# A change to a kernel

A Trainium2 kernel in raw Bass. Each change is traced through the code before it is run; then its result is given, and at the end why.

## The inputs

From the reference program:

~~~python
kernel_name = 'mk_gnn_preln_d4_gnn_r8_69f7ee'
~~~

The reference program's inputs, by name, type and shape:

~~~text
x: float32 [12500, 64]
src: int32 [200000]
dst: int32 [200000]
edge_attr_16: float32 [200000, 16]
edge_type_8: int32 [200000]
edge_weight: float32 [200000]
edge_weight1: float32 [200000, 1]
node_type_4: int32 [12500]
L0_gnn_Wk: float32 [4, 64, 64]
L0_gnn_Wq: float32 [4, 64, 64]
L0_gnn_Wv: float32 [4, 64, 64]
L0_gnn_Wa: float32 [4, 64, 64]
L0_gnn_rel_att: float32 [4, 8, 16, 16]
L0_gnn_rel_msg: float32 [4, 8, 16, 16]
L0_gnn_rel_pri: float32 [4, 8]
L1_gnn_Wa: float32 [64, 64]
L1_gnn_att_w: float32 [128, 1]
L1_gnn_Wg: float32 [64, 64]
L1_gnn_gate_w: float32 [192, 1]
L2_gnn_coeff: float32 [64, 4]
L3_gnn_W1: float32 [144, 64]
L3_gnn_b1: float32 [64]
L3_gnn_W2: float32 [144, 64]
L3_gnn_b2: float32 [64]
L3_gnn_W3: float32 [144, 64]
L3_gnn_b3: float32 [64]
~~~

## The kernel

This version passes the check below. Parts that the changes do not touch are left out, as marked.

~~~python
from contextlib import ExitStack
import numpy as np
import concourse.bass as bass
from concourse import mybir
ALU = mybir.AluOpType
ACT = mybir.ActivationFunctionType
AX = mybir.AxisListType.X
F32 = mybir.dt.float32
BF16 = mybir.dt.bfloat16
F16 = mybir.dt.float16
I32 = mybir.dt.int32
U32 = mybir.dt.uint32
P = 128
N = 12500
E = 200000
D = 64
H = 4
HS = D // H
NT = 4
ET = 8
ED = 16
T = -(-N // P)
# ... lines 23 to 26 left out
J = -(-E // (P * C)) * C
NC = J // C
EP = P * J
# ... lines 30 to 34 left out
GRP = 14
assert T % GRP == 0
GROUPS = T // GRP
LNG = 8
LNGS = -(-T // LNG)
HOT = GROUPS * P
# ... lines 41 to 47 left out
BIG = 1e30
# ... lines 49 to 52 left out
G1 = 2 * D + 2
# ... lines 54 to 57 left out
BATCHES = -(-QUADS // BATCH)
ARENA = 25600
def wait(eng, sem, value):
    if isinstance(value, int) and value <= 0:
        return
    eng.wait_ge(sem, value)
    if not isinstance(value, int) and eng is CARRIER.get("sync"):
        eng.sem_inc(CARRIER["passed"], 1)
CARRIER = {}
def loop(eng, count, body):
    body(0)
    with eng.Fori(1, count) as i:
        body(i)
# ... lines 71 to 73 left out
def sl(i, scale, offset, size):
    start = i * scale + offset
    return slice(start, start + size) if isinstance(start, int) else bass.ds(start, size)
# ... lines 77 to 86 left out
    g.X = sb("X", [P, T, D])
    g.H = sb("Hn", [P, T, D])
    g.keep = sb("keep", [P, J])
# ... lines 90 to 92 left out
    g.spread = sb("spread", [P, J])
    g.first = sb("first", [P, 1], I32)
    g.first_s = sb("first_s", [P, 1], I32)
    g.fix = sb("fix", [P, 1], I32)
    g.start_i = sb("start_i", [P, T], I32)
    g.end_i = sb("end_i", [P, T], I32)
    g.deg = sb("deg", [P, T])
    g.onehot_type = sb("types", [P, T, NT])
    g.ident = sb("ident", [P, P])
# ... lines 102 to 109 left out
    g.W1 = sb("W1", [P, 132])
    g.w2row = sb("w2row", [P, D])
    g.a2row = sb("a2row", [P, D])
# ... lines 113 to 116 left out
    g.small = sb("small", [P, 8, T])
# ... lines 118 to 126 left out
    g.s_tab = dram("s_tab", [NP, 1])
    g.s_start = dram("s_start", [EP + NP, 1])
    g.tab0 = dram("tab0", [NP * ET, 2 * D])
    g.tab1 = dram("tab1", [NP, G1])
    g.tab3 = dram("tab3", [NP, D])
    g.rows0 = dram("rows0", [EP + P + 1, R0])
# ... lines 133 to 136 left out
def new_sem(nc, ctx, name):
    handle = ctx.enter_context(nc.semaphore(name))
    LAYER.append(handle)
    return handle
def pool_sem(g, name):
    return g.new_pool_sem(name)
# ... lines 143 to 145 left out
        def _(sp):
            for handle in LAYER:
                sp.sem_clear(handle)
    LAYER.clear()
LAYER = []
def view(g, at, *shape, dt=F32):
    n = int(np.prod(shape))
    if dt in (BF16, F16):
        ap = g.arena[:, at:at + -(-n // 2)].bitcast(dt)[:, 0:n]
        end = at + -(-n // 2)
    else:
        ap = g.arena[:, at:at + n]
        end = at + n
        if dt != F32:
            ap = ap.bitcast(dt)
    assert end <= ARENA, end
    if len(shape) == 2:
        ap = ap.rearrange("p (a b) -> p a b", b=shape[1])
    if len(shape) == 3:
        ap = ap.rearrange("p (a b c) -> p a b c", b=shape[1], c=shape[2])
    return ap, end
def halves(g):
    at = ARENA - J
    hi, at = view(g, at, J, dt=BF16)
    lo, at = view(g, at, J, dt=BF16)
# ... lines 171 to 173 left out
def load_phase(nc, ctx, g, a):
    sem = lambda n: new_sem(nc, ctx, "ld_" + n)
    s_pad, s_load, s_const, s_v, s_idx, s_zero = map(sem, ("pad", "load", "const", "v", "idx", "zero"))
    s_pe = sem("pe")
    at = 0
    dst, at = view(g, at, J, dt=I32)
    prev, at = view(g, at, J, dt=I32)
    et, at = view(g, at, J, dt=I32)
    src, idx8 = g.src[:, :], g.spread[:, :].bitcast(I32)
    zeros, at = view(g, at, J)
    ty, at = view(g, at, P, dt=I32)
    tyf, at = view(g, at, P)
    low, at = view(g, at, J, dt=I32)
    hi, lo = halves(g)
    att, at = view(g, at, ET, D)
    attT, at = view(g, at, ET, D)
    pri, at = view(g, at, ET)
    waT, at = view(g, at, 2 * D)
    iota_i, at = view(g, at, P, dt=I32)
    vecs, at = view(g, at, 8)
    a2cols, at = view(g, at, P)
    wraw, at = view(g, at, 2, D)
    nin = [0]
    with nc.psum_tensor("ld_att", [P, ET, D], F32) as ps_att, \
            nc.psum_tensor("ld_b", [P, ET, D], F32) as ps_b, \
            nc.psum_tensor("ld_w", [P, 512], F32) as ps_w, nc.Block() as block:
# ... lines 200 to 249 left out
        def _(act):
            act.wait_ge(s_pad, 1)
            n_zero = [0]
            def zero(out, in_):
                act.dma_start(out, in_).then_inc(s_zero, 16)
                n_zero[0] += 1
            zero(g.s_start[0:EP, :].rearrange("(p j) a -> p (j a)", p=P), zeros[:, 0:J])
            for rows, width in ((g.rows0, R0), (g.rows1, R1), (g.rows3, R3), (g.rows3b, D)):
                zero(rows[EP:EP + P, :], zeros[:, 0:width])
                zero(rows[EP + P:EP + P + 1, :], zeros[0:1, 0:width])
            act.wait_ge(s_zero, 16 * n_zero[0])
        @block.gpsimd
        def _(pool):
            pool.memset(g.ident[:, :], 0.0).then_inc(s_const, 1)
            pool.iota(iota_i, pattern=[[1, P]], base=0, channel_multiplier=0).then_inc(s_const, 1)
            pool.wait_ge(s_const, 2)
            pool.affine_select(out=g.ident[:, :], in_=g.ident[:, :], compare_op=ALU.not_equal, fill=1.0,
                               base=0, pattern=[[-1, P]], channel_multiplier=1).then_inc(s_const, 1)
# ... lines 268 to 367 left out
NORM_OPS = 8
def norm_buffers(g, at):
    xs, at = view(g, at, GRP, D)
    mean, at = view(g, at, GRP)
    var, at = view(g, at, GRP)
# ... lines 373 to 376 left out
    cols, full = sl(i, GRP, 0, GRP), [P, GRP, D]
# ... lines 378 to 398 left out
def scatter_starts(pool, g, rows, value, s_scat):
    for t in range(T):
        pool.indirect_dma_start(out=rows, out_offset=bass.IndirectOffsetOnAxis(ap=g.start_i[:, t:t + 1].bitcast(U32), axis=0),
                                in_=value(t), in_offset=None).then_inc(s_scat, 16)
def gather_ends(pool, g, rows, out, s_end, s_landed):
    def landed(step):
        pool.wait_ge(s_end[step % 2], 16 * GRP * (step // 2 + 1))
        pool.sem_inc(s_landed, 1)
    for step in range(T // GRP):
        for t in range(step * GRP, step * GRP + GRP):
            pool.indirect_dma_start(out=out(t), out_offset=None, in_=rows,
                                    in_offset=bass.IndirectOffsetOnAxis(ap=g.end_i[:, t:t + 1].bitcast(U32), axis=0))\
                .then_inc(s_end[step % 2], 16)
        if step:
            landed(step - 1)
    landed(T // GRP - 1)
def attention_nodes_phase(nc, ctx, g):
    sem = lambda n: new_sem(nc, ctx, "an_" + n)
    s_v, s_root, s_hm, s_tr, s_ht, s_kv, s_kvc, s_q, s_tab, s_tca, s_qdone, s_zero, s_blank = map(sem, (
        "v", "root", "masked", "turned", "turned_copied", "kv", "kv_copied", "q_copied", "tab", "tab_copied",
        "q_stored", "zeroed", "blank"))
    s_hot, s_cnt, s_pe, s_const, s_start, s_look, s_d = map(sem, (
        "hot", "cnt", "pe", "const", "starts", "ends_stored", "d"))
    s_lkd = pool_sem(g, "looked")
    s_scat = pool_sem(g, "scattered")
# ... lines 424 to 427 left out
    at = 0
    q, at = view(g, at, T, D)
    hm, at = view(g, at, GROUP, NT * D)
    ht, kv, tb = ([None] * 2 for _ in range(3))
    for b in range(2):
        ht[b], at = view(g, at, 2 * P)
        kv[b], at = view(g, at, P)
        tb[b], at = view(g, at, 2 * 512)
    zeros, at = view(g, at, C * D // 2)
    sq, _ = view(g, at, T, D)
# ... lines 438 to 444 left out
    tri, at = view(g, at, P)
    ones, at = view(g, at, P)
    node, at = view(g, at, T)
    node_i, at = view(g, at, T, dt=I32)
    part_i, at = view(g, at, 1, dt=I32)
    part, at = view(g, at, 1)
    look, at = view(g, at, 1, dt=I32)
    f, at = view(g, at, 8)
    assert at <= ARENA - J
    incl, tot, offs, start, has = (g.small[:, k, :] for k in range(3, 8))
    tab = g.tab0.rearrange("(t p e) c -> t p (e c)", p=P, e=ET)
    q_rows = g.q_start[0:EP, :].rearrange("(p c j) f -> p c (j f)", p=P, c=2 * NC)
    with ExitStack() as inner:
        bank = lambda n: inner.enter_context(nc.psum_tensor("an_" + n, [P, 512], F32))
        ps_c = bank("count")
        ps_t = bank("turn")
        ps_k = [bank(f"kv{b}") for b in range(2)]
        ps_b = [[bank(f"tab{b}{k}") for k in range(2)] for b in range(2)]
        block = inner.enter_context(nc.Block())
# ... lines 464 to 474 left out
            def body(i, n):
                wait(dve, s_tr, i * GROUP)
                v.tensor_tensor(hm[:, 0:n, :].rearrange("p a (k f) -> p a k f", k=NT),
                                g.H[:, sl(i, GROUP, 0, n), :].unsqueeze(2).to_broadcast([P, n, NT, D]),
                                g.onehot_type[:, sl(i, GROUP, 0, n), :].unsqueeze(3).to_broadcast([P, n, NT, D]),
                                ALU.mult).then_inc(s_hm, 1)
                for b in range(2):
                    wait(dve, s_cnt, i * 2 + (b - 1))
                    cols = sl(i, 2 * C, b * C, C)
                    v.tensor_tensor(hot_lo[b], g.iota_b[:, :].unsqueeze(1).to_broadcast([P, C, P]),
                                    lo[:, cols].unsqueeze(2).to_broadcast([P, C, P]), ALU.is_equal)
                    v.tensor_tensor(hot_hi[b], g.iota_b[:, 0:T].unsqueeze(1).to_broadcast([P, C, T]),
                                    hi[:, cols].unsqueeze(2).to_broadcast([P, C, T]), ALU.is_equal)\
                     .then_inc(s_hot, 1)
# ... lines 489 to 552 left out
            def body(i, n):
                for x in range(-2, n):
                    if x + 2 < n:
                        copy_turned(i, x + 2)
                    if 0 <= x + 1 < n:
                        copy_kv(i, x + 1)
                    if x >= 0:
                        copy_tab(i, x)
# ... lines 561 to 563 left out
            def turn(i, x):
                if x == 0:
                    pe.wait_ge(s_hm, i + 1)
                wait(pe, s_ht, i * GROUP + x)
                for k in range(2):
                    ins = nc.tensor.transpose(ps_t[:, k * P:k * P + P], hm[:, x, 2 * k * D:2 * k * D + 2 * D],
                                              g.ident[:, :])
                ins.then_inc(s_tr, 1)
# ... lines 572 to 615 left out
            def body(i, n):
                for k in range(4):
                    sp.dma_start(q_rows[:, sl(i, 4, k, 1), :].rearrange("p a n -> p (a n)"), zeros).then_inc(s_zero, 16)
                for x in range(n):
                    wait(sp, s_tca, i * GROUP + (x + 1))
                    sp.dma_start(tab[sl(i, GROUP, x, 1), :, :].rearrange("a p n -> (a p) n"), tb[x % 2])\
                      .then_inc(s_st[x % 2], 16)
# ... lines 623 to 664 left out
    for to, of in copies:
        ins = nc.scalar.copy(to, of)
    ins.then_inc(s_flags, 1)
def attention_edges_phase(nc, ctx, g):
    sem = lambda n: new_sem(nc, ctx, "ae_" + n)
    s_init, s_qe, s_prod, s_score, s_max, s_diff, s_args, s_exp, s_wtd, s_rows = map(sem, (
        "init", "q_spread", "products", "scores", "maxima", "diffs", "exp_args", "exps", "weighted",
        "rows"))
    s_qin, s_st = ([sem(n + str(b)) for b in range(2)] for n in ("q_in", "stored"))
    s_gath = [pool_sem(g, f"gathered{b}") for b in range(2)]
    s_first = pool_sem(g, "first")
    s_flags, s_den = sem("flags"), sem("weights")
    at = 0
# ... lines 678 to 682 left out
    a_, at = view(g, at, C, H)
    args_flat, at = view(g, at, 2 * C * H)
    args = args_flat.rearrange("p (a b h) -> p a b h", a=2, h=H)
    wts, at = view(g, at, C, H)
    q_rows = g.q_start[0:EP, :].rearrange("(p j) f -> p j f", p=P)
    with nc.psum_tensor("ae_keep", [P, J], F32) as keep, \
            nc.psum_tensor("ae_exps", [P, 2, C, H], F32) as exps, nc.Block() as block:
        decay, prob = exps[:, 0], exps[:, 1]
        @block.gpsimd
        def _(pool):
            pool.indirect_dma_start(out=qin[1][:, C - 1, :], out_offset=None, in_=g.q_tab,
                                    in_offset=bass.IndirectOffsetOnAxis(ap=g.first[:, 0:1].bitcast(U32), axis=0))\
                .then_inc(s_first, 16)
            gather_columns(pool, g.tab0, g.spread, kvr, s_gath, s_rows)
        @block.sync
        def _(sp):
            def body(i):
                for b in range(2):
                    wait(sp, s_qe, i * 2 + b)
                    wait(sp, s_prod, i * 2 + (b - 1))
                    sp.dma_start(qin[b], q_rows[:, sl(i, 2 * C, b * C, C), :]).then_inc(s_qin[b], 16)
            unroll(PAIRS, body)
            for b in range(2):
                wait(sp, s_st[b], 16 * PAIRS)
        @block.scalar
        def _(act):
            to_psum(nc, act, [(keep[:, :], g.keep[:, :])], s_flags)
            def body(i):
                for b in range(2):
                    act.wait_ge(s_args, i * 2 + (b + 1))
                    nc.scalar.activation(exps[:, :, :, :], args, ACT.Exp).then_inc(s_exp, 1)
                    nc.scalar.activation(wts, args[:, 1], ACT.Exp).then_inc(s_den, 1)
                    store_rows(act, i, b, g.rows0, R0, out, s_rows, s_st)
            unroll(PAIRS, body)
# ... lines 717 to 773 left out
def carry_phase(nc, ctx, g, tag, rows, width, last, soft, peak=None):
    sem = lambda n: new_sem(nc, ctx, tag + "_" + n)
    s_v, s_pe, s_a, s_put = map(sem, ("v", "pe", "a", "put"))
    s_row = pool_sem(g, "fixed_rows")
    at = ARENA - 13 * (P + 2)
    bufs = []
    for _ in range(11):
        x, at = view(g, at, P + 1)
        bufs.append(x)
    rep, carry_m, carry_s, decay, own, own_s, back_m, back_s, top, row_rep, peak_carry = bufs
    row, _ = view(g, ARENA - 13 * (P + 2) - 140, width)
    with nc.psum_tensor(tag + "_t", [P, 512], F32) as ps, nc.psum_tensor(tag + "_b", [P, 512], F32) as pb, \
            nc.Block() as block:
        first, count = soft[0:2]
        group2 = peak if soft and peak else None
        @block.gpsimd
        def _(pool):
            fix = bass.IndirectOffsetOnAxis(ap=g.fix[:, 0:1].bitcast(U32), axis=0)
            pool.indirect_dma_start(out=row, out_offset=None, in_=rows, in_offset=fix)\
                .then_inc(s_row, 16)
            pool.wait_ge(s_put, 1)
            pool.indirect_dma_start(out=rows, out_offset=fix, in_=row, in_offset=None).then_inc(s_row, 16)
            pool.wait_ge(s_row, 32)
# ... lines 797 to 805 left out
        def _(pe):
            nc.tensor.transpose(ps[0:count, 0:P], last[:, 0:count], g.ident[:, :])
            pe.wait_ge(s_v, 2)
            nc.tensor.transpose(ps[0:count, P:2 * P], rep[:, 0:count], g.ident[:, :])
            if group2:
                k0, k = group2
                nc.tensor.transpose(ps[0:k, 2 * P:3 * P], last[:, k0:k0 + k], g.ident[:, :]).then_inc(s_pe, 1)
            else:
                nc.tensor.transpose(ps[0:count, 2 * P:3 * P], last[:, 0:count], g.ident[:, :]).then_inc(s_pe, 1)
            pe.wait_ge(s_v, 9)
            nc.tensor.transpose(pb[:, 0:count], carry_m[0:count, 0:P], g.ident[0:count, 0:count])
            ins = nc.tensor.transpose(pb[:, P:P + count], carry_s[0:count, 0:P], g.ident[0:count, 0:count])
            if group2:
                ins = nc.tensor.transpose(pb[:, 2 * P:2 * P + k], peak_carry[0:k, 0:P], g.ident[0:k, 0:k])
            ins.then_inc(s_pe, 1)
        @block.scalar
        def _(act):
            act.wait_ge(s_v, 6)
            nc.scalar.activation(decay[0:count, 0:P], decay[0:count, 0:P], ACT.Exp)
            nc.scalar.activation(own[0:count, 0:P], own[0:count, 0:P], ACT.Exp).then_inc(s_a, 1)
            act.wait_ge(s_v, 12)
            nc.scalar.activation(back_m[:, 0:count], back_m[:, 0:count], ACT.Exp)
            nc.scalar.activation(row_rep[:, 0:count], row_rep[:, 0:count], ACT.Exp).then_inc(s_a, 1)
        @block.vector
        def _(dve):
# ... lines 831 to 836 left out
            v.tensor_tensor_scan(out=carry_m[0:count, 1:P + 1], data0=g.penT[0:count, :],
                                 data1=ps[0:count, P:2 * P], initial=-BIG, op0=ALU.add, op1=ALU.max)\
             .then_inc(s_v, 1)
            if group2:
                k = group2[1]
                v.tensor_tensor_scan(out=peak_carry[0:k, 1:P + 1], data0=g.penT[0:k, :],
                                     data1=ps[0:k, 2 * P:3 * P], initial=-BIG, op0=ALU.add, op1=ALU.max)
# ... lines 844 to 854 left out
            v.tensor_tensor_scan(out=carry_s[0:count, 1:P + 1], data0=decay[0:count, 0:P],
                                 data1=own_s[0:count, 0:P], initial=0.0, op0=ALU.mult, op1=ALU.add)\
# ... lines 857 to 866 left out
            dve.wait_ge(s_a, 2)
            v.tensor_tensor(row[:, 0:count], row[:, 0:count], row_rep[:, 0:count], ALU.mult)
            v.tensor_tensor(back_s[:, 0:count], pb[:, P:P + count], back_m[:, 0:count], ALU.mult).then_inc(s_v, 1)
            dve.wait_ge(s_v, 13)
            if group2:
# ... lines 872 to 900 stand in the diff
                dve.wait_ge(s_v, i * 3 + 2)
                v.tensor_tensor(msg.rearrange("p t (h d) -> p t h d", h=H),
# ... lines 903 to 931 stand in the diff
                for k in range(4):
# ... lines 933 to 942 stand in the diff
                            c = 2 * (x % 2) + k
                            ins = nc.tensor.matmul(ps_o[half][:, at_:at_ + D], ht[y % 2][:, c * P:c * P + P],
# ... lines 945 to 951 stand in the diff
        for y in range(n):
            act.wait_ge(s_tr, i * n + (y + 1))
            if not free:
                wait(act, s_mm, i * n + max(y - 1, 0))
            copy(y).then_inc(s_ht, 1)
        return
    def turn_next(y):
        if y == 0:
            pe.wait_ge(s_ready, i + 1)
        wait(pe, s_ht, i * n + max(y - 1, 0))
        turn(y).then_inc(s_tr, 1)
    turn_next(0)
    for y in range(n):
        if y + 1 < n:
# ... lines 966 to 1064 stand in the diff
        "init", "scores", "maxima", "diffs", "exp_args", "exps", "weighted", "rows"))
    s_st = [sem("stored" + str(b)) for b in range(2)]
    s_gath = [pool_sem(g, f"gathered{b}") for b in range(2)]
    at = 0
    rin, out = ([None] * 2 for _ in range(2))
    for b in range(2):
        rin[b], at = view(g, at, C, G1)
        out[b], at = view(g, at, C, R1)
    e, at = view(g, at, C)
    u, at = view(g, at, C)
    args, at = view(g, at, 2, C)
# ... lines 1076 to 1090 stand in the diff
        def _(act):
            to_psum(nc, act, [(pen[:, :], g.pen[:, :]), (more[:, 0:J], g.pre[:, :])], s_flags)
            def body(i):
                for b in range(2):
                    act.wait_ge(s_args, i * 2 + (b + 1))
                    nc.scalar.activation(exps, args, ACT.Exp).then_inc(s_exp, 1)
                    nc.scalar.activation(wts, args[:, 1], ACT.Exp).then_inc(s_den, 1)
                    store_rows(act, i, b, g.rows1, R1, out, s_rows, s_st)
            unroll(PAIRS, body)
        @block.vector
        def _(dve):
# ... lines 1102 to 1107 stand in the diff
                for b in range(2):
                    o, before, r = out[b], out[1 - b], rin[b]
                    cols = sl(i, 2 * C, b * C, C)
                    c = i * 2 + b
                    pre = more[:, cols]
                    dve.wait_ge(s_gath[b], i * (16 * C) + 16 * C)
                    v.tensor_tensor(e, r[:, :, 2 * D], pre, ALU.mult)
                    v.tensor_tensor(u, r[:, :, 2 * D + 1], pre, ALU.mult)
                    v.tensor_tensor(r[:, :, D:2 * D], r[:, :, D:2 * D],
                                    pre.unsqueeze(2).to_broadcast([P, C, D]), ALU.mult).then_inc(s_x, 1)
                    dve.wait_ge(s_x, c * 3 + 1)
                    v.tensor_tensor(e, e, g.spread[:, cols], ALU.add).then_inc(s_x, 1)
                    dve.wait_ge(s_x, c * 3 + 2)
                    v.scalar_tensor_tensor(out=e, in0=e, scalar=0.01, in1=e, op0=ALU.mult, op1=ALU.max)\
                     .then_inc(s_x, 1)
                    dve.wait_ge(s_x, c * 3 + 3)
                    wait(dve, s_st[b], i * 16)
                    wait(dve, s_rows, c)
                    v.tensor_tensor_scan(out=o[:, :, M], data0=pen[:, cols], data1=e,
                                         initial=before[:, C - 1, M:M + 1], op0=ALU.add, op1=ALU.max)\
# ... lines 1128 to 1135 left out
                    for f in range(D):
                        v.tensor_tensor_scan(out=o[:, :, GM + f], data0=pen[:, cols], data1=r[:, :, D + f],
                                             initial=before[:, C - 1, GM + f:GM + f + 1], op0=ALU.add, op1=ALU.max)
                    v.tensor_tensor_scan(out=o[:, :, U], data0=g.keep[:, cols], data1=u,
                                         initial=before[:, C - 1, U:U + 1], op0=ALU.mult, op1=ALU.add)
                    dve.wait_ge(s_exp, c + 1)
                    v.tensor_tensor(r[:, :, 0:D], r[:, :, 0:D], prob.unsqueeze(2).to_broadcast([P, C, D]), ALU.mult)\
                     .then_inc(s_wtd, 1)
                    dve.wait_ge(s_den, c + 1)
                    v.tensor_tensor_scan(out=o[:, :, DEN], data0=decay, data1=wts,
                                         initial=before[:, C - 1, DEN:DEN + 1], op0=ALU.mult, op1=ALU.add)
                    dve.wait_ge(s_wtd, c + 1)
                    for f in range(D):
                        ins = v.tensor_tensor_scan(out=o[:, :, f], data0=decay, data1=r[:, :, f],
                                                   initial=before[:, C - 1, f:f + 1], op0=ALU.mult, op1=ALU.add)
                    ins.then_inc(s_rows, 1)
            unroll(PAIRS, body)
    return out[1]
def gated_end_phase(nc, ctx, g, a, agg):
    sem = lambda n: new_sem(nc, ctx, "po_" + n)
    s_v, s_a, s_n, s_root, s_g, s_gsum = map(sem, ("v", "a", "norm", "root", "g", "g_sums"))
    s_pad, s_load, s_tabd, s_sin, s_w, s_prep = map(sem, ("pad", "load", "tabd", "spread_in", "w", "prepared"))
    s_scan, s_d, s_hot, s_hot_lo, s_stat, s_cnt = map(sem, ("spread", "data", "hot", "hot_lo", "stationary", "counted"))
    s_piece, s_left = sem("pieces"), sem("left")
    s_away, s_hot2 = sem("distances"), sem("hot_act")
    s_u, s_upd = sem("u"), sem("updates")
    s_x, s_mean, s_sub, s_sq, s_var, s_sd, s_rstd, s_h, s_tab = map(sem, (
        "x", "mean", "centred", "squares", "var", "deviation", "rstd", "h", "tab"))
    s_end = [pool_sem(g, f"ends{n}") for n in range(GROUPS)]
    s_scat, s_first = pool_sem(g, "scattered"), pool_sem(g, "first")
    full = [P, GRP, D]
    OPS = 10
    at = T * R1
    prod, at = view(g, at, GRP, D)
    rden, at = view(g, at, GRP)
    deg1, at = view(g, at, GRP)
    mean, at = view(g, at, GRP)
    gate, at = view(g, at, GRP)
    norm, at = norm_buffers(g, at)
    early = at
    at = early
    hi, at = view(g, at, J)
    lo, at = view(g, at, J, dt=BF16)
    w6, at = view(g, at, J)
    iota_hi, at = view(g, at, HOT, dt=F16)
    iota_lo, at = view(g, at, GRP, C, dt=BF16)
    second, at = view(g, at, D)
    mask, at = view(g, at, GRP)
    fv, at = view(g, at, 1)
    one, at = view(g, at, 1)
# ... lines 1186 to 1190 left out
    tile, at = view(g, 0, J, dt=I32)
    grp, at = view(g, at, J, dt=I32)
    low, at = view(g, at, J, dt=I32)
    scaled, at = view(g, at, J, dt=I32)
    assert at <= early
    ring, at = view(g, 0, RING, HOT, dt=BF16)
# ... lines 1197 to 1206 left out
    at = 0
    u_sb, at = view(g, at, GROUPS, P)
# ... lines 1209 to 1216 left out
        bank = lambda n: inner.enter_context(nc.psum_tensor("po_" + n, [P, 512], F32))
        ps_u = inner.enter_context(nc.psum_tensor("po_u", [P, 2, 512], F32))
        ps_x = [inner.enter_context(nc.psum_tensor(f"po_x{b}", [P, 2, 512], F32)) for b in range(2)]
        half = HOT // 2
        block = inner.enter_context(nc.Block())
# ... lines 1222 to 1522 left out
def conv_layer(nc, ctx, g, a, k, out_rows):
    sem = lambda n: new_sem(nc, ctx, f"cv{k}_" + n)
    s_init, s_flags, s_rows = map(sem, ("init", "flags", "rows"))
    s_scaled, s_tr, s_ht, s_mm, s_z = map(sem, ("scaled", "turned", "turned_copied", "multiplied", "z"))
# ... lines 1527 to 1532 left out
    s_end = [pool_sem(g, f"ends{n}") for n in range(BATCHES)]
    width = R3 if k == 0 else D
    table_rows = g.rows3 if k == 0 else g.rows3b
    K_Z = D if k == 0 else K17
    K_T = K17 if k == 0 else D
    at = 0
    rin, rows, ea, hd, ht = ([None] * 2 for _ in range(5))
# ... lines 1540 to 1542 left out
        rows[b], at = view(g, at, C, width)
    for b in range(2):
        ea[b], at = view(g, at, C, ED)
    z, at = view(g, at, T, D)
    for b in range(2):
        hd[b], at = view(g, at, K17)
        ht[b], at = view(g, at, QUAD * P)
    carry, at = view(g, at, P + 1)
# ... lines 1551 to 1558 left out
    with ExitStack() as inner:
# ... lines 1560 to 1565 left out
        def _(pool):
            gather_columns(pool, g.tab3, g.src, rin, s_gath, s_rows)
            fix = bass.IndirectOffsetOnAxis(ap=g.fix[:, 0:1].bitcast(U32), axis=0)
            for b in range(2):
                pool.wait_ge(s_st[b], 16 * PAIRS)
            pool.indirect_dma_start(out=row, out_offset=None, in_=table_rows, in_offset=fix).then_inc(s_row, 16)
            pool.wait_ge(s_put, 1)
            pool.indirect_dma_start(out=table_rows, out_offset=fix, in_=row, in_offset=None).then_inc(s_row, 16)
            pool.wait_ge(s_row, 32)
            pool.wait_ge(s_last, 1)
            for n in range(BATCHES):
                for t in range(*batch_tiles(n)):
                    ends = bass.IndirectOffsetOnAxis(ap=g.end_i[:, t:t + 1].bitcast(U32), axis=0)
                    pool.indirect_dma_start(out=cat[:, t, 0:width], out_offset=None, in_=table_rows, in_offset=ends)\
                        .then_inc(s_end[n], 16)
# ... lines 1581 to 1661 left out
        def _(pe):
            def turn(t):
                b = t % 2
                pe.wait_ge(s_scaled, t + 1)
                wait(pe, s_ht, t - 1)
                nc.tensor.transpose(ps_t[b][0:K_Z, 0:P], hd[b][:, 0:K_Z], g.ident[:, :]).then_inc(s_tr, 1)
            turn(0)
            for t in range(T):
# ... lines 1670 to 1672 left out
                pe.wait_ge(s_ht, t + 1)
                wait(pe, s_z, t - 1)
                nc.tensor.matmul(ps_o[b][:, 0:D], ht[b][0:K_Z, 0:P], g.Wz[0:K_Z, k, :], start=True, stop=True)\
                  .then_inc(s_mm, 1)
            pe.wait_ge(s_rows, NC)
            pe.wait_ge(s_ht, T)
            nc.tensor.transpose(ps_t[0][0:width, 0:P], last, g.ident[:, :]).then_inc(s_last, 1)
            pe.wait_ge(s_chain, 2)
            nc.tensor.transpose(ps_t[1][:, 0:width], carry[0:width, 0:P], g.ident[0:width, 0:width]).then_inc(s_back, 1)
# ... lines 1682 to 1685 left out
            def turn_rows(q):
                tiles = quad_tiles(q)
                pe.wait_ge(s_end[q // BATCH], 16 * (batch_tiles(q // BATCH)[1] - batch_tiles(q // BATCH)[0]))
# ... lines 1689 to 1693 left out
            for q in range(QUADS):
# ... lines 1695 to 1698 left out
                for x, t in enumerate(quad_tiles(q)):
                    ins = nc.tensor.matmul(ps_o[q % 2][:, x * D:x * D + D], ht[q % 2][0:K_T, x * P:x * P + P],
# ... lines 1701 to 1703 left out
        def _(dve):
# ... lines 1705 to 1708 left out
            v.memset(rows[1][:, C - 1, :], 0.0).then_inc(s_init, 1)
            dve.wait_ge(s_init, 1)
            dve.wait_ge(s_flags, 1)
            for c in range(NC):
                b = c % 2
                cols = slice(c * C, c * C + C)
                before = rows[1 - b]
                dve.wait_ge(s_gath[b], (c // 2 + 1) * 16 * C)
                wait(dve, s_st[b], c // 2 * 16)
                wait(dve, s_rows, c)
                if k == 0:
                    dve.wait_ge(s_ea[b], 16 * sum(2 + (LAST > x * C) for x in range(b, c + 1, 2)))
                    for f in range(ED):
                        v.tensor_tensor_scan(out=rows[b][:, :, D + f], data0=keep[:, cols], data1=ea[b][:, :, f],
                                             initial=before[:, C - 1, D + f:D + f + 1], op0=ALU.mult, op1=ALU.add)
                for f in range(D):
                    ins = v.tensor_tensor_scan(out=rows[b][:, :, f], data0=keep[:, cols], data1=rin[b][:, :, f],
                                               initial=before[:, C - 1, f:f + 1], op0=ALU.mult, op1=ALU.add)
                ins.then_inc(s_rows, 1)
            dve.wait_ge(s_last, 1)
            v.tensor_tensor_scan(out=carry[0:width, 1:P + 1], data0=g.allT[0:width, :], data1=ps_t[0][0:width, 0:P],
                                 initial=0.0, op0=ALU.mult, op1=ALU.add).then_inc(s_chain, 1)
# ... lines 1731 to 1735 left out
            v.tensor_tensor(row, row, ps_t[1][:, 0:width], ALU.add).then_inc(s_put, 1)
            dve.wait_ge(s_z, T)
            if k == 2:
                v.tensor_tensor(z, z, g.X[:, :, :], ALU.add).then_inc(s_zx, 1)
                dve.wait_ge(s_zx, 1)
            for q in range(QUADS):
                tiles = quad_tiles(q)
                cols = slice(tiles[0], tiles[-1] + 1)
                dve.wait_ge(s_cmm, q + 1)
                ins = v.tensor_tensor((g.H if k < 2 else g.X)[:, cols, :].rearrange("p t f -> p (t f)"),
                                      z[:, cols, :].rearrange("p t f -> p (t f)"),
                                      ps_o[q % 2][:, 0:len(tiles) * D], ALU.add).then_inc(s_sum, 1)
                if k == 0:
                    v.tensor_copy(g.E17[:, cols, 0:ED], cat[:, cols, D:D + ED])
def graph_layers(nc, a, out):
    with ExitStack() as whole:
        g = alloc(nc, whole)
        CARRIER["sync"] = nc.sync
        CARRIER["passed"] = whole.enter_context(nc.semaphore("sync_passed"))
        with ExitStack() as ctx:
            load_phase(nc, ctx, g, a)
            clear_semaphores(nc)
        with ExitStack() as ctx:
            attention_nodes_phase(nc, ctx, g)
            last = attention_edges_phase(nc, ctx, g)[:, C - 1, :]
            agg, _ = view(g, 0, T, R0)
            last = keep_last(nc, g, last, R0)
# ... lines 1763 to 1772 stand in the diff
            carry_phase(nc, ctx, g, "e1", g.rows1, R1, last,
                       soft=(0, D + 2, [(D + 2, 0, D + 1), (None, D + 1, 1)]), peak=(D + 3, D))
            gated_end_phase(nc, ctx, g, a, agg)
            clear_semaphores(nc)
        for k in range(3):
            with ExitStack() as ctx:
                conv_layer(nc, ctx, g, a, k, out)
                clear_semaphores(nc)
def keep_last(nc, g, last, width):
    to, _ = view(g, ARENA - 13 * (P + 2) - 140 - 140, width)
    with nc.Block() as block:
        @block.vector
        def _(dve):
            nc.vector.tensor_copy(to, last)
# ... lines 1787 to 1806 left out
~~~

## The check

Each version is built for the chip and then run in the instruction-level simulator with its race detector on. The run must end, and the outputs must be finite and agree with the reference within bounds. A version can fail by a data race, a semaphore race, a deadlock, NaN or inf, wrong values, a read of memory that it has not written, or a refusal by the build. The simulator fills memory that was never written with NaN and refuses most reads of bytes that still belong to an earlier tile. The race detector takes semaphore waits and drains, with what follows from them, as order. Queue order serves between TensorE's matmuls and transposes, except in the row-tile case below; on another engine it does not order a compute instruction's write after an earlier compute instruction's read, whatever the distance. It also counts as data races, when nothing orders them, two engines on one PSUM bank and 32-partition quadrant, reads included; two matmuls from different row tiles of one tiling mode into one bank and quadrant; and two Pool instructions in which different Q7 cores both read or both write the same 16 partitions, the cores being counted from each operand's start partition. A wait on an engine's compute instruction covers its earlier compute instructions. Most reads of SBUF or PSUM bytes last written under another tensor's name are refused, padding included.

## Change 1, to the kernel above

~~~diff
--- before.py
+++ after.py
@@ -872,29 +872,61 @@
                 k0, k = group2
                 v.tensor_tensor(row[:, k0:k0 + k], row[:, k0:k0 + k], pb[:, 2 * P:2 * P + k], ALU.max)
             v.tensor_tensor(row[:, 0:count], row[:, 0:count], back_s[:, 0:count], ALU.add).then_inc(s_put, 1)
-def attention_out_phase(nc, ctx, g, agg):
+def attention_end_phase(nc, ctx, g, agg):
     sem = lambda n: new_sem(nc, ctx, "ao_" + n)
     s_v, s_hm, s_tr, s_ht, s_mm, s_x = map(sem, ("v", "masked", "turned", "turned_copied", "multiplied", "x"))
-    s_landed, s_n, s_root = sem("landed"), sem("norm"), sem("root")
-    s_end = [pool_sem(g, f"ends{b}") for b in range(2)]
+    s_n, s_root, s_dot, s_s2 = map(sem, ("norm", "root", "dots", "s2"))
+    s_htr, s_hht, s_hmm, s_rows, s_gate, s_tab, s_tabd = map(sem, (
+        "h_turned", "h_copied", "h_multiplied", "table_rows", "gate", "tab", "tabd"))
+    s_end = [pool_sem(g, f"ends{n}") for n in range(GROUPS)]
+    g.s_scattered = pool_sem(g, "scattered")
+    W = 132
+    HALF = GRP // 2
     at = T * R0
     hm, at = view(g, at, GRP, NT * D)
-    ht = [None] * 2
+    ht, hht, rows = ([None] * 2 for _ in range(3))
     for b in range(2):
         ht[b], at = view(g, at, 4 * P)
+        hht[b], at = view(g, at, P)
+        rows[b], at = view(g, at, GRP, W)
     den, at = view(g, at, GRP, H)
     msg, at = view(g, at, GRP, D)
+    dots, at = view(g, at, GRP, D)
     norm, at = norm_buffers(g, at)
+    s2 = g.small[:, 6, :]
     with ExitStack() as inner:
-        ps_t = [inner.enter_context(nc.psum_tensor(f"ao_t{b}", [P, 512], F32)) for b in range(2)]
-        ps_o = [inner.enter_context(nc.psum_tensor(f"ao_o{b}", [P, 512], F32)) for b in range(2)]
+        bank = lambda n: inner.enter_context(nc.psum_tensor("ao_" + n, [P, 512], F32))
+        ps_t, ps_o, ps_ht, ps_r = ([bank(f"{n}{b}") for b in range(2)] for n in ("t", "o", "ht", "r"))
         block = inner.enter_context(nc.Block())
+        @block.gpsimd
+        def _(pool):
+            for i in range(GROUPS):
+                for t in range(i * GRP, i * GRP + GRP):
+                    at = bass.IndirectOffsetOnAxis(ap=g.end_i[:, t:t + 1].bitcast(U32), axis=0)
+                    pool.indirect_dma_start(out=agg[:, t, :], out_offset=None, in_=g.rows0, in_offset=at)\
+                        .then_inc(s_end[i], 16)
+            for i in range(GROUPS):
+                pool.wait_ge(s_s2, i + 1)
+                for t in range(i * GRP, i * GRP + GRP):
+                    at = bass.IndirectOffsetOnAxis(ap=g.start_i[:, t:t + 1].bitcast(U32), axis=0)
+                    pool.indirect_dma_start(out=g.s_start, out_offset=at, in_=s2[:, t:t + 1], in_offset=None)\
+                        .then_inc(g.s_scattered, 16)
+        @block.sync
+        def _(sp):
+            for i in range(GROUPS):
+                wait(sp, s_rows, HALF * (i + 1))
+                sp.dma_start(g.tab1.rearrange("(t p) f -> p t f", p=P)[:, i * GRP:i * GRP + GRP, :], rows[i % 2][:, :, 0:G1])\
+                  .then_inc(s_tab, 16)
+            wait(sp, s_s2, GROUPS)
+            sp.dma_start(g.s_tab.rearrange("(p t) a -> p (t a)", p=P), s2).then_inc(s_tabd, 16)
+            wait(sp, s_tab, 16 * GROUPS)
+            wait(sp, s_tabd, 16)
         @block.vector
         def _(dve):
             v = nc.vector
             def take(i):
-                cols = sl(i, GRP, 0, GRP)
-                dve.wait_ge(s_landed, i + 1)
+                cols = slice(i * GRP, i * GRP + GRP)
+                dve.wait_ge(s_end[i], 16 * GRP)
                 v.tensor_scalar(den, agg[:, cols, D:D + H], 1e-30, None, ALU.max).then_inc(s_v, 1)
                 dve.wait_ge(s_v, i * 3 + 1)
                 v.reciprocal(den, den).then_inc(s_v, 1)
@@ -903,29 +935,57 @@
                                 agg[:, cols, 0:D].rearrange("p t (h d) -> p t h d", h=H),
                                 den.unsqueeze(3).to_broadcast([P, GRP, H, HS]), ALU.mult).then_inc(s_v, 1)
                 dve.wait_ge(s_v, i * 3 + 3)
-                wait(dve, s_tr, i * (GRP // 2))
+                wait(dve, s_tr, i * HALF)
                 v.tensor_tensor(hm.rearrange("p a (k f) -> p a k f", k=NT),
                                 msg.unsqueeze(2).to_broadcast([P, GRP, NT, D]),
-                                g.onehot_type[:, sl(i, GRP, 0, GRP), :].unsqueeze(3).to_broadcast([P, GRP, NT, D]),
+                                g.onehot_type[:, cols, :].unsqueeze(3).to_broadcast([P, GRP, NT, D]),
                                 ALU.mult).then_inc(s_hm, 1)
             def give(i):
+                cols = slice(i * GRP, i * GRP + GRP)
                 for b in range(2):
-                    dve.wait_ge(s_mm, i * (GRP // 2) + (4 + 3 * b))
-                    xt = g.X[:, sl(i, GRP, b * (GRP // 2), GRP // 2), :].rearrange("p a f -> p (a f)")
-                    v.tensor_tensor(xt, xt, ps_o[b][:, 0:GRP // 2 * D], ALU.add).then_inc(s_x, 1)
+                    dve.wait_ge(s_mm, i * HALF + (4 + 3 * b))
+                    xt = g.X[:, i * GRP + b * HALF:i * GRP + (b + 1) * HALF, :].rearrange("p a f -> p (a f)")
+                    v.tensor_tensor(xt, xt, ps_o[b][:, 0:HALF * D], ALU.add).then_inc(s_x, 1)
                 dve.wait_ge(s_x, i * 2 + 2)
                 norm_cols(nc, dve, g, i, norm, s_n, s_root)
-            take_give(dve, take, give)
-        @block.gpsimd
-        def _(pool):
-            gather_ends(pool, g, g.rows0, lambda t: agg[:, t, :], s_end, s_landed)
+                dve.wait_ge(s_n, (i + 1) * NORM_OPS)
+                v.tensor_tensor(dots, g.H[:, cols, :], g.a2row[:, :].unsqueeze(1).to_broadcast([P, GRP, D]), ALU.mult)\
+                 .then_inc(s_dot, 1)
+                dve.wait_ge(s_dot, i + 1)
+                v.tensor_reduce(s2[:, cols], dots, AX, ALU.add).then_inc(s_s2, 1)
+            def keep_gate(i):
+                dve.wait_ge(s_rows, HALF * (i + 1))
+                v.tensor_copy(g.small[:, 7, i * GRP:i * GRP + GRP], rows[i % 2][:, :, 131]).then_inc(s_gate, 1)
+            take(0)
+            for i in range(GROUPS):
+                if i + 1 < GROUPS:
+                    take(i + 1)
+                if i >= 2:
+                    keep_gate(i - 2)
+                give(i)
+            keep_gate(GROUPS - 2)
+            keep_gate(GROUPS - 1)
         @block.scalar
         def _(act):
-            def body(i):
+            def rows_of_group(i):
+                for y in range(HALF):
+                    n = i * HALF + y
+                    act.wait_ge(s_htr, n + 1)
+                    wait(act, s_hmm, n - 1)
+                    nc.scalar.copy(hht[y % 2], ps_ht[y % 2][:, 0:P]).then_inc(s_hht, 1)
+                    act.wait_ge(s_hmm, n + 1)
+                    if y == 0:
+                        wait(act, s_tab, 16 * (i - 1))
+                        wait(act, s_gate, i - 1)
+                    nc.scalar.copy(rows[i % 2][:, 2 * y:2 * y + 2, :].rearrange("p a f -> p (a f)"),
+                                   ps_r[y % 2][:, 0:2 * W]).then_inc(s_rows, 1)
+            for i in range(GROUPS):
                 turn_pairs(None, act, i, None, None, lambda y: nc.scalar.copy(ht[y % 2], ps_t[y % 2][:, :]),
                            s_hm, s_tr, s_ht, s_mm)
+                if i:
+                    rows_of_group(i - 1)
                 norm_root(nc, act, i, norm, s_n, s_root)
-            loop(act, T // GRP, body)
+            rows_of_group(GROUPS - 1)
         @block.tensor
         def _(pe):
             def turn(y):
@@ -933,10 +993,10 @@
                     ins = nc.tensor.transpose(ps_t[y % 2][:, k * P:k * P + P],
                                               hm[:, 2 * y + k // 2, k % 2 * P:k % 2 * P + P], g.ident[:, :])
                 return ins
-            def body(i):
+            def out_of_group(i):
                 def multiply(y):
                     for x in (2 * y, 2 * y + 1):
-                        half, at_ = x // (GRP // 2), x % (GRP // 2) * D
+                        half, at_ = x // HALF, x % HALF * D
                         if at_ == 0:
                             wait(pe, s_x, i * 2 + (half - 1))
                         for k in range(2):
@@ -945,7 +1005,31 @@
                                                    g.Wout[:, k, :], start=(k == 0), stop=(k == 1))
                     return ins
                 turn_pairs(pe, None, i, turn, multiply, None, s_hm, s_tr, s_ht, s_mm)
-            loop(pe, T // GRP, body)
+            def rows_of_group(i):
+                pe.wait_ge(s_n, (i + 1) * NORM_OPS)
+                def turn_h(y):
+                    n = i * HALF + y
+                    wait(pe, s_hht, n - 1)
+                    t = i * GRP + 2 * y
+                    nc.tensor.transpose(ps_ht[y % 2][:, 0:P], g.H[:, t:t + 2, :].rearrange("p a f -> p (a f)"), g.ident[:, :])\
+                      .then_inc(s_htr, 1)
+                turn_h(0)
+                for y in range(HALF):
+                    n = i * HALF + y
+                    if y + 1 < HALF:
+                        turn_h(y + 1)
+                    pe.wait_ge(s_hht, n + 1)
+                    wait(pe, s_rows, n - 1)
+                    for b in range(2):
+                        r = slice(b * D, b * D + D)
+                        ins = nc.tensor.matmul(ps_r[y % 2][:, b * W:b * W + W], hht[y % 2][r, :], g.W1[r, :],
+                                               start=True, stop=True)
+                    ins.then_inc(s_hmm, 1)
+            for i in range(GROUPS):
+                out_of_group(i)
+                if i:
+                    rows_of_group(i - 1)
+            rows_of_group(GROUPS - 1)
 def turn_pairs(pe, act, i, turn, multiply, copy, s_ready, s_tr, s_ht, s_mm, free=False):
     n = GRP // 2
     if act is not None:
@@ -966,99 +1050,6 @@
             turn_next(y + 1)
         pe.wait_ge(s_ht, i * n + (y + 1))
         multiply(y).then_inc(s_mm, 1)
-def take_give(dve, take, give):
-    take(0)
-    with dve.Fori(1, T // GRP) as i:
-        take(i)
-        give(i - 1)
-    give(T // GRP - 1)
-def spread_steps_pool(pool, g, value, s_tabd, s_scat, s_first, first_val):
-    scatter_starts(pool, g, g.s_start, lambda t: value[:, t:t + 1], s_scat)
-    pool.wait_ge(s_tabd, 16)
-    pool.indirect_dma_start(out=first_val, out_offset=None, in_=g.s_tab,
-                            in_offset=bass.IndirectOffsetOnAxis(ap=g.first_s[:, 0:1].bitcast(U32), axis=0))\
-        .then_inc(s_first, 16)
-    pool.wait_ge(s_scat, 16 * T)
-def gated_nodes_phase(nc, ctx, g):
-    sem = lambda n: new_sem(nc, ctx, "gn_" + n)
-    s_v, s_h, s_tr, s_ht, s_mm, s_n, s_tab, s_tabd, s_sin = map(sem, (
-        "v", "h", "turned", "turned_copied", "multiplied", "n", "tab", "tabd", "spread_in"))
-    s_scat, s_first = pool_sem(g, "scattered"), pool_sem(g, "first")
-    W = 132
-    at = 0
-    nodes, at = view(g, at, T, W)
-    hc, at = view(g, at, GRP * D)
-    ht = [None] * 2
-    for b in range(2):
-        ht[b], at = view(g, at, P)
-    fv, at = view(g, at, 1)
-    dots, at = view(g, at, T, D)
-    s2 = g.small[:, 6, :]
-    with ExitStack() as inner:
-        ps_t = [inner.enter_context(nc.psum_tensor(f"gn_t{b}", [P, 512], F32)) for b in range(2)]
-        ps_o = [inner.enter_context(nc.psum_tensor(f"gn_o{b}", [P, 512], F32)) for b in range(4)]
-        block = inner.enter_context(nc.Block())
-        @block.vector
-        def _(dve):
-            v = nc.vector
-            v.tensor_tensor(dots, g.H[:, :, :], g.a2row[:, :].unsqueeze(1).to_broadcast([P, T, D]), ALU.mult)\
-             .then_inc(s_v, 1)
-            dve.wait_ge(s_v, 1)
-            v.tensor_reduce(s2, dots, AX, ALU.add).then_inc(s_v, 1)
-            def take(i):
-                wait(dve, s_tr, i * (GRP // 2))
-                v.tensor_copy(hc, g.H[:, sl(i, GRP, 0, GRP), :].rearrange("p a f -> p (a f)")).then_inc(s_h, 1)
-            loop(dve, T // GRP, take)
-            dve.wait_ge(s_n, T // 2)
-            v.tensor_copy(g.small[:, 7, :], nodes[:, :, 131])
-            dve.wait_ge(s_first, 16)
-            dve.wait_ge(s_sin, 16)
-            v.tensor_tensor_scan(out=g.spread[:, :], data0=g.keep[:, :], data1=g.spread[:, :], initial=fv,
-                                 op0=ALU.mult, op1=ALU.add)
-        @block.scalar
-        def _(act):
-            def body(i):
-                def give(y):
-                    act.wait_ge(s_mm, i * (GRP // 2) + (y + 1))
-                    for b in range(2):
-                        ins = nc.scalar.copy(nodes[:, sl(i, GRP, 2 * y + b, 1), :].rearrange("p a f -> p (a f)"),
-                                             ps_o[2 * (y % 2) + b][:, 0:W])
-                    ins.then_inc(s_n, 1)
-                def copy(y):
-                    if y:
-                        give(y - 1)
-                    return nc.scalar.copy(ht[y % 2], ps_t[y % 2][:, 0:P])
-                turn_pairs(None, act, i, None, None, copy, s_h, s_tr, s_ht, s_mm, free=True)
-                give(GRP // 2 - 1)
-            loop(act, T // GRP, body)
-        @block.tensor
-        def _(pe):
-            def turn(y):
-                return nc.tensor.transpose(ps_t[y % 2][:, 0:P], hc[:, 2 * y * D:2 * y * D + P], g.ident[:, :])
-            def body(i):
-                def multiply(y):
-                    wait(pe, s_n, i * (GRP // 2) + max(y - 1, 0))
-                    for b in range(2):
-                        r = slice(b * D, b * D + D)
-                        ins = nc.tensor.matmul(ps_o[2 * (y % 2) + b][:, 0:W], ht[y % 2][r, :], g.W1[r, :],
-                                               start=True, stop=True)
-                    return ins
-                turn_pairs(pe, None, i, turn, multiply, None, s_h, s_tr, s_ht, s_mm)
-            loop(pe, T // GRP, body)
-        @block.sync
-        def _(sp):
-            wait(sp, s_v, 2)
-            sp.dma_start(g.s_tab.rearrange("(p t) a -> p (t a)", p=P), s2).then_inc(s_tabd, 16)
-            wait(sp, s_scat, 16 * T)
-            sp.dma_start(g.spread[:, :], g.s_start[0:EP, :].rearrange("(p j) a -> p (j a)", p=P)).then_inc(s_sin, 16)
-            wait(sp, s_n, T // 2)
-            sp.dma_start(g.tab1.rearrange("(t p) f -> p t f", p=P), nodes[:, :, 0:G1]).then_inc(s_tab, 16)
-            wait(sp, s_tab, 16)
-            wait(sp, s_tabd, 16)
-        @block.gpsimd
-        def _(pool):
-            pool.wait_ge(s_v, 2)
-            spread_steps_pool(pool, g, s2, s_tabd, s_scat, s_first, fv)
 def gated_edges_phase(nc, ctx, g):
     sem = lambda n: new_sem(nc, ctx, "ge_" + n)
     s_init, s_x, s_max, s_diff, s_args, s_exp, s_wtd, s_rows = map(sem, (
@@ -1076,15 +1067,22 @@
     wts, at = view(g, at, C)
     DEN, U, M, GM = D, D + 1, D + 2, D + 3
     s_flags, s_den = sem("flags"), sem("weights")
+    s_first, s_sin, s_spread = pool_sem(g, "first"), sem("spread_in"), sem("spread")
+    fv, at = view(g, at, 1)
     with nc.psum_tensor("ge_pen", [P, J], F32) as pen, nc.psum_tensor("ge_pre", [P, J + 2 * C], F32) as more, \
             nc.Block() as block:
         exps = more[:, J:J + 2 * C].rearrange("p (a b) -> p a b", a=2)
         decay, prob = exps[:, 0], exps[:, 1]
         @block.gpsimd
         def _(pool):
+            pool.indirect_dma_start(out=fv, out_offset=None, in_=g.s_tab,
+                                    in_offset=bass.IndirectOffsetOnAxis(ap=g.first_s[:, 0:1].bitcast(U32), axis=0))\
+                .then_inc(s_first, 16)
             gather_columns(pool, g.tab1, g.src, rin, s_gath, s_rows)
         @block.sync
         def _(sp):
+            sp.wait_ge(g.s_scattered, 16 * T)
+            sp.dma_start(g.spread[:, :], g.s_start[0:EP, :].rearrange("(p j) a -> p (j a)", p=P)).then_inc(s_sin, 16)
             for b in range(2):
                 wait(sp, s_st[b], 16 * PAIRS)
         @block.scalar
@@ -1102,6 +1100,11 @@
             v = nc.vector
             v.memset(out[1][:, C - 1, 0:M], 0.0)
             v.memset(out[1][:, C - 1, M:R1], -BIG).then_inc(s_init, 1)
+            dve.wait_ge(s_first, 16)
+            dve.wait_ge(s_sin, 16)
+            v.tensor_tensor_scan(out=g.spread[:, :], data0=g.keep[:, :], data1=g.spread[:, :], initial=fv,
+                                 op0=ALU.mult, op1=ALU.add).then_inc(s_spread, 1)
+            dve.wait_ge(s_spread, 1)
             dve.wait_ge(s_init, 1)
             dve.wait_ge(s_flags, 1)
             def body(i):
@@ -1763,10 +1766,9 @@
             carry_phase(nc, ctx, g, "e0", g.rows0, R0, last,
                        soft=(0, D + H, [(D + H + h, h * HS, HS) for h in range(H)]
                              + [(D + H + h, D + h, 1) for h in range(H)]))
-            attention_out_phase(nc, ctx, g, agg)
+            attention_end_phase(nc, ctx, g, agg)
             clear_semaphores(nc)
         with ExitStack() as ctx:
-            gated_nodes_phase(nc, ctx, g)
             last = gated_edges_phase(nc, ctx, g)[:, C - 1, :]
             agg, _ = view(g, 0, T, R1)
             last = keep_last(nc, g, last, R1)
~~~

### Trace

1. The diff, hunk by hunk.
- `attention_out_phase` becomes `attention_end_phase`: one pool semaphore per group in `s_end`, a `g.s_scattered`, and new arena buffers `hht`, `rows`, `dots`. PSUM goes from 4 banks to 8 (`t`, `o`, `ht`, `r`, two each).
- Pool: gathers per group, then `s_start` scatters after `s_s2`. SP: stores of `tab1` per group and of `s_tab`.
- Vector: python loop, `s2` dots, and `keep_gate` copying column 131 of `rows`.
- Scalar: `rows_of_group` copies `ps_ht` to `hht` and `ps_r` to `rows`.
- Tensor: `out_of_group`, and `rows_of_group` with an H transpose and two W1 matmuls per y.
- `take_give`, `spread_steps_pool` and `gated_nodes_phase` are removed.
- `gated_edges_phase` gains the `fv` gather, the spread load and the spread scan. The driver renames one call and drops another.

2. Sizes. `T = 98`, `GRP = 14`, `GROUPS = 7`, `HALF = 7`. The carry call's columns run to `D + 2H`, so R0 is 72 and agg takes 7056 words. hm 3584, ht 1024, hht 256, rows 3696, den 56, msg 896 and dots 896 bring it to 17464. The norm buffers are partly left out; the printed part starts with 896 words and two of 14. That is well over 5 KiB below the 25600-word limit. PSUM: eight `[P, 512]` F32 tensors are eight 2 KiB banks, exactly all of them, provided nothing else is held open; the carry phase's two are scoped by its `with`.

3. Can the four engines lock? Vector: `take(0)`, `take(1)`, `give(0)`. `take(1)` waits `s_tr >= 7`, which PE meets in `out_of_group(0)` with no `s_x` wait (values -1 and 0). `give(0)` needs `s_mm` 4 and 7. Its norm needs ACT's `norm_root(0)`, which comes right after `turn_pairs` 0.
At i=1 ACT runs `turn_pairs(1)`, `rows_of_group(0)`, `norm_root(1)`, and PE runs `out_of_group(1)`, `rows_of_group(0)`. The latter waits `s_n >= 8`, given by `give(0)`.
At i=3 ACT's `rows_of_group(2)` waits `s_tab >= 16` and `s_gate >= 1`; `keep_gate(0)` ran on Vector at i=2, before `give(2)`. At the end `rows_of_group(6)` waits `s_gate >= 5`, and `keep_gate(4)` ran at i=6. No cycle appears.

4. Buffer reuse across the odd `HALF`. y=6 and the next group's y=0 both use index 0, so is a wait on `n - 1` one short? For `ps_ht[0]` at n=7, PE waits `s_hht >= 6`, yet PE already passed `pe.wait_ge(s_hht, n + 1)` with n=6, giving 7. For `hht[0]`, ACT already passed `act.wait_ge(s_hmm, 7)`. For `ps_r[0]` at n=7, `wait(pe, s_rows, 6)` alone is short, but `pe.wait_ge(s_hht, 8)` stands before it, and that ACT copy follows the `rows` copy of n=6 on ACT; a wait on a compute instruction covers earlier compute instructions of that engine.

5. `rows[i % 2]` rewritten at group i: ACT waits for `s_tab` at 16*(i-1), which is the count after the stores of groups 0 to i-2. Two stores could be in flight on one semaphore. Store i-1 waits `s_rows >= 7*i`, and that value is reached before ACT starts group i. So at i=2, stores 0 and 1 may both be pending, and `s_tab >= 16` might be filled partly by store 1's engine completions. The Trainium skill's DMA page warns of this sharing: an intermediate count does not say which transfer landed. That is a possible semaphore race, or a data race on `rows[0]`.

6. Vector hazards. `dots` is rewritten by `give(i+1)` after `dve.wait_ge(s_n, ...)`, whose later Vector instructions cover the earlier reduce. `den` and `msg` sit behind `s_v` waits. `hm` sits behind `s_tr`. `keep_gate` writes a separate slice, slot 7, while `s2` is slot 6.

7. The two W1 matmuls. The lines are `r = slice(b * D, b * D + D)` and `nc.tensor.matmul(ps_r[y % 2][:, b * W:b * W + W], hht[y % 2][r, :], g.W1[r, :], start=True, stop=True)`.
With b=0 the operands lie on partitions 0 to 63; with b=1 on 64 to 127. Contraction is 64 rows, so these are row tiles 0 and 64 of one tiling mode. Output is all 128 partitions (`hht` has 128 columns), columns 0:132 and 132:264 of the same tensor, bytes 0 to 1055 of one 2 KiB bank.
Are these two ordered? No wait stands between them; only the second carries `then_inc(s_hmm, 1)`. Queue order serves between TensorE's matmuls and transposes except across row tiles of one tiling mode in one bank and quadrant, which is exactly this case. The Trainium skill's PSUM page states that two TensorE writes from different row tiles of one tiling mode into one bank and quadrant raise a collision.
The removed `gated_nodes_phase` used `ps_o[2 * (y % 2) + b]`, four banks, so b=0 and b=1 never shared one. The new code folds them into one bank.

8. Could the other matmuls separate them? Between b=0 and b=1 nothing is issued. The first instance is i=0, y=0, at PE's i=1 trip, on every schedule. The accumulate bits are no additional problem: each matmul is a complete group, `start=True, stop=True`, on disjoint columns.

9. Remaining places. `out_of_group` contracts over 128 partitions, so it forms no row tiles. The H transposes also use all 128.
In `gated_edges_phase`, the scan is guarded by `s_first` and `s_sin`, and `s_spread` precedes the use of `g.spread`. Its scan runs over itself elementwise, as the removed one did. `fv` is written by the gather before the scan reads it.
`g.s_scattered` is waited one phase later, after a `clear_semaphores` call; `new_pool_sem` is left out, so whether its count survives cannot be settled. The scatters follow `s_s2` per group, and `s_tab` is stored after all groups, with `s_tabd` awaited in the phase.

10. Weighing. The row-tile pair in one bank is certain on every schedule and met at the first table-row product, before the third group's store reuse and before the next phase. The shared `s_tab` count is a secondary possibility. The forecast is a data race, as a PSUM bank conflict between two matmuls.

Verdict before the run: it fails with a data race (chance of passing: 4 in 100).

### Result

The version failed with a data race.

~~~text
PsumBankConflict: PSUM bank conflict (core 0): PE WRITE(ao_r0) and the earlier PE WRITE(ao_r0) both use PSUM bank 6, partitions 0-31, and nothing orders them: the earlier instruction is PE instruction #2491 and engine PE is only synchronized with PE instructions through #2489. PSUM collision: two Tensor Engine matmuls from different row tiles (stationary operands at SBUF partitions 0 and 64, tiling mode 64x128) write the same PSUM bank quadrant (partitions 0-127 and 0-127) without ordering. The PE array runs different row tiles of one tiling mode concurrently; on trn2 this is NRT error 1004 (PSUM_COLLISION) at 4 or more fp32 columns per matmul and silently wrong sums at 1-2 columns.
Prior Instruction I-13441 :  PE Matmult wait:S[ao_h_copied]>=1 out=[dt.float32@ao_r0_set:[[512, 128], [1, 132]]] in=[dt.float32@W1_set:[[132, 64], [1, 132]], dt.float32@arena_set+11152:[[25600, 64], [1, 128]]] start_tensor_calc=True stop_tensor_calc=True tile_size=(64, 128) tile_position=(0, 0) 
Current Instruction I-13442 :  PE Matmult out=[dt.float32@ao_r0_set+132:[[512, 128], [1, 132]]] in=[dt.float32@W1_set+8448:[[132, 64], [1, 132]], dt.float32@arena_set+1649552:[[25600, 64], [1, 128]]] start_tensor_calc=True stop_tensor_calc=True tile_size=(64, 128) tile_position=(64, 0)  update:S[ao_h_multiplied]++1
~~~

## Trying a fix

Step 7 found this fault: instructions I-13441 and I-13442 are the b=0 and b=1 W1 products, tile positions (0, 0) and (64, 0), both in ao_r0, bank 6. All eight banks are taken, so a wait must separate them. Step 5's shared s_tab count needs ordered stores too.

~~~diff
--- before.py
+++ after.py
@@ -877,4 +877,5 @@
     s_v, s_hm, s_tr, s_ht, s_mm, s_x = map(sem, ("v", "masked", "turned", "turned_copied", "multiplied", "x"))
     s_n, s_root, s_dot, s_s2 = map(sem, ("norm", "root", "dots", "s2"))
+    s_half = sem("h_half")
     s_htr, s_hht, s_hmm, s_rows, s_gate, s_tab, s_tabd = map(sem, (
         "h_turned", "h_copied", "h_multiplied", "table_rows", "gate", "tab", "tabd"))
@@ -916,4 +917,5 @@
             for i in range(GROUPS):
                 wait(sp, s_rows, HALF * (i + 1))
+                wait(sp, s_tab, 16 * i)
                 sp.dma_start(g.tab1.rearrange("(t p) f -> p t f", p=P)[:, i * GRP:i * GRP + GRP, :], rows[i % 2][:, :, 0:G1])\
                   .then_inc(s_tab, 16)
@@ -1025,4 +1027,7 @@
                         ins = nc.tensor.matmul(ps_r[y % 2][:, b * W:b * W + W], hht[y % 2][r, :], g.W1[r, :],
                                                start=True, stop=True)
+                        if b == 0:
+                            ins.then_inc(s_half, 1)
+                            pe.wait_ge(s_half, n + 1)
                     ins.then_inc(s_hmm, 1)
             for i in range(GROUPS):
~~~

The b=1 product now waits for the completed b=0 product, and s_half rises once per n, so n + 1 is exact while s_hmm keeps its counts. Store i starts only after the 16 * i increments of earlier stores, so Scalar's s_tab wait is exact. Neither wait depends on later work, so no cycle arises. The remaining risk is a hidden fault, chiefly whether g.s_scattered survives into the next phase, since new_pool_sem is left out. Chance of passing: 83 in 100.

The patched version passed the check.

The run confirms that the patched version builds, ends and agrees; it was not run on a chip. The `s_half` wait cures the bank fault and gives up the overlap of the two halves. "so a wait must separate them" is too strong: both products could take operands from partitions 0 to 63, in one row tile. The `s_tab` line, which no run tested alone, also gives up overlap between stores from different `rows` buffers; separate counts would keep it.

## Why change 1 failed

The rule that decides the case is in the check and in the Trainium skill's PSUM page: different row tiles of one tiling mode may not write one bank and quadrant unordered, and queue order does not serve there. The removed `gated_nodes_phase` split the rows the same way, but `ps_o[2 * (y % 2) + b]` gave each half its own bank. A chip would be harmed: 132 fp32 columns is past the 4 at which the page measured error 1004 (this kernel was not run there).

The trace in hindsight. The forecast was right, and steps 7 and 8 decided it: the lines, the row tiles and the first instance at i=0, y=0 hold. The message's arena offset 11152 equals 7056 + 3584 + 512, which agrees with the R0 of 72 inferred in step 2. Step 5's shared `s_tab` count was not reported by the failing run. Its reasoning holds by the code: store i-1 is ordered neither after Scalar's wait nor after the increments of store i-2 that the wait counts. The patched version orders each store after the earlier ones, so the pass does not test the old form. Step 6 on `dots` leans on the left-out body of `norm_cols`, and step 9 left the life of `g.s_scattered` open because `new_pool_sem` is left out; the pass shows only that the simulator accepts both.

To carry over. When matmuls whose operands start at different partitions (here 0 and 64) are folded from separate PSUM tensors into one, check that no two row tiles of one tiling mode write the same bank and quadrant without a wait or an explicit drain between them; disjoint columns do not help.
